# A change to a kernel

A Trainium2 kernel in raw Bass. Each change is traced through the code before it is run; then its result is given, and at the end why.

## The inputs

From the reference program:

~~~python
kernel_name = 'mk_gnn_ffn_d1_gnn_r8_6712c6'
~~~

The reference program's inputs, by name, type and shape:

~~~text
x: float32 [12500, 256]
src: int32 [200000]
dst: int32 [200000]
edge_weight: float32 [200000]
L0_gnn_W: float32 [256, 256]
L0_gnn_b: float32 [256]
L0_ffn_W_gat: float32 [256, 16]
L0_ffn_att_src: float32 [4, 4]
L0_ffn_att_dst: float32 [4, 4]
L0_ffn_b_gat: float32 [16]
L0_ffn_ln_gamma: float32 [16]
L0_ffn_ln_beta: float32 [16]
L0_ffn_W1: float32 [4, 256, 512]
L0_ffn_b1: float32 [4, 512]
L0_ffn_W2: float32 [4, 512, 256]
L0_ffn_b2: float32 [4, 256]
L0_ffn_edge_index: int32 [2, 131072]
~~~

## The kernel

This version passes the check below. Parts that the changes do not touch are left out, as marked.

~~~python
from contextlib import ExitStack
import concourse.bass as bass
from concourse import mybir
F32 = mybir.dt.float32
BF16 = mybir.dt.bfloat16
I32 = mybir.dt.int32
ALU = mybir.AluOpType
ACT = mybir.ActivationFunctionType
AX_X = mybir.AxisListType.X
ds = bass.ds
P = 128
NODES = 12500
FEAT = 256
TILES = -(-NODES // P)
NPAD = TILES * P
FULL_TILES = NODES // P
LAST_ROWS = NODES - FULL_TILES * P
CH = 7
CHUNKS = TILES // CH
# ... lines 20 to 28 left out
HALVES = FEAT // P
GEDGES = 131072
# ... lines 31 to 37 stand in the diff
HID = 2 * FEAT
HE = HEADS * EXPERTS
FB = HID // P
# ... lines 41 to 46 stand in the diff
BIG = 1.5e38
SLOPE = 0.2
class Shared:
    pass
class Count:
    def __init__(self, eng, sem, start=0):
        self.eng, self.sem, self.n = eng, sem, start
    def inc(self, ins):
        self.n += 1
        return ins.then_inc(self.sem, 1)
    def done(self, ins):
        self.inc(ins)
        self.eng.wait_ge(self.sem, self.n)
def build(nc, x, src, dst, edge_weight, W, b, W_gat, att_src, att_dst, b_gat, gamma, beta,
# ... lines 61 to 64 left out
    feats = dram("feats", (NPAD, FEAT))
    m.x1_dram = dram("x1_dram", (NPAD, FEAT))
    m.y_dram = dram("y_dram", (NPAD, EXPERTS, FEAT))
    m.row_dram = dram("row_dram", (NPAD, ROWF))
    m.adst_dram = dram("adst_dram", (NPAD, HEADS))
    m.adst_first = dram("adst_first", (GEDGES, HEADS))
    m.state_dram = dram("state_dram", (GEDGES, STATE))
    with ExitStack() as top:
        def sem(name):
            return top.enter_context(nc.semaphore(name))
        def keep(name, shape, dt=F32):
            return top.enter_context(nc.sbuf_tensor(name, shape, dt))
        m.ident = keep("ident", [P, P])
        m.ones = keep("ones", [P, P])
        m.iota = keep("iota", [P, P])
        m.eps = keep("eps", [P, 1])
# ... lines 81 to 84 left out
        m.first_pos = keep("first_pos", [P, TILES], I32)
        m.last_pos = keep("last_pos", [P, TILES], I32)
        m.has_edges = keep("has_edges", [P, TILES])
        m.node_row = keep("node_row", [P, TILES, ROWF])
        m.node_dst = keep("node_dst", [P, TILES, HEADS])
        m.mean = keep("mean", [P, TILES])
        m.rstd = keep("rstd_all", [P, TILES])
        m.shift = keep("shift", [P, TILES])
# ... lines 93 to 96 left out
        with ExitStack() as part1:
            def sb(name, shape, dt=F32):
                return part1.enter_context(nc.sbuf_tensor(name, shape, dt))
# ... lines 100 to 103 left out
            m.step_tile = sb("step_tile", [P, STEPS], I32)
            m.step_code = sb("step_code", [P, STEPS], I32)
# ... lines 106 to 113 stand in the diff
            segment_softmax(nc, sem, m)
        combine(nc, sem, b_gat, gamma, beta, out, m)
def layernorm_and_plan(nc, sem, x, src, dst, ew, feats, m):
    with ExitStack() as ctx:
        def sb(name, shape, dt):
            return ctx.enter_context(nc.sbuf_tensor(name, shape, dt))
        XB = 4
# ... lines 121 to 124 left out
        rstd = sb("rstd", [P, XB, CH], F32)
        shift = sb("a_shift", [P, XB, CH], F32)
# ... lines 127 to 147 left out
        s_past = sem("a_past")
        s_var, s_std, s_norm = sem("a_var"), sem("a_std"), sem("a_norm")
        s_rcp = sem("a_reciprocal")
        s_v, s_t, s_ev = sem("a_statistics"), sem("a_turned"), sem("a_turn_read")
# ... lines 152 to 158 left out
        block = ctx.enter_context(nc.Block())
        @block.sync
        def _(sp):
            def load(n, k):
                if isinstance(n, int) and n == CHUNKS - 1:
                    sp.dma_start(xin[:, k, 0:CH - 1, :], x_tiles[:, n * CH:FULL_TILES, :]).then_inc(s_xin[k], 16)
                    sp.wait_ge(s_clear, 1)
                    sp.dma_start(xin[0:LAST_ROWS, k, CH - 1, :], x[FULL_TILES * P:NODES, :]).then_inc(s_xin[k], 16)
# ... lines 167 to 213 left out
            def deviation(n, k):
                act.wait_ge(s_var, n + 1)
                act.activation(rstd[:, k, :], mv[:, k, :, 1], ACT.Sqrt, bias=m.eps[:, 0:1]).then_inc(s_std, 1)
# ... lines 217 to 239 left out
        def _(v):
# ... lines 241 to 291 left out
            v.sem_inc(s_ev, 1)
# ... lines 293 to 308 left out
            v.sem_inc(s_ev, 1)
# ... lines 310 to 313 left out
            for n in range(CHUNKS // XB * XB, CHUNKS):
                if n == CHUNKS - 1:
                    v.wait_ge(s_norm, n - XB + 1)
                    v.memset(xin[:, n % XB, CH - 1, :], 0.0).then_inc(s_clear, 1)
# ... lines 318 to 320 left out
            v.wait_ge(s_norm, CHUNKS)
        @block.tensor
        def _(pe):
# ... lines 324 to 334 left out
            pe.wait_ge(s_ev, 4)
            for q in range(4):
# ... lines 337 to 343 stand in the diff
            return ctx.enter_context(nc.sbuf_tensor(name, shape, dt))
        def pb(name, cols=512):
            return ctx.enter_context(nc.psum_tensor(name, [P, cols], F32))
# ... lines 347 to 350 left out
        key_i = [m.seg_keep[:].bitcast(I32), m.src_sorted[:], key[2].bitcast(I32)]
        sign = sb("sign", [P, 2])
        shift_dn = sb("shift_dn", [P, P])
        lastd = sb("lastd", [P, 2])
        first = sb("first", [P, 2], I32)
# ... lines 356 to 359 left out
        zero_b = sb("b_zeros", [1, FEAT], BF16)
        sums = sb("sums", [P, FEAT])
        sums_t = sb("sums_t", [P, FEAT])
        xs = sb("x_ring", [P, XS, FEAT])
        x1 = sb("x1", [P, 2, FEAT])
# ... lines 365 to 373 stand in the diff
        s_got = [sem(f"b_gathered{k}") for k in range(RING)]
        s_past = sem("b_past")
        s_rel, s_hot, s_mm = sem("b_rel"), sem("b_hot_ready"), sem("b_step_multiplied")
        s_s = sem("b_sort")
# ... lines 378 to 383 stand in the diff
        s_xin, s_x1o = sem("b_x_loaded"), [sem("b_x1_stored0"), sem("b_x1_stored1")]
        block = ctx.enter_context(nc.Block())
# ... lines 386 to 393 stand in the diff
            if k >= 11:
                turned_keys.append(cur)
# ... lines 396 to 400 left out
                for _ in range(10):
                    cur = 1 - cur
# ... lines 403 to 408 stand in the diff
            sp.dma_start(key_i[1], edge_index[0, :].rearrange("(p j) -> p j", p=P)).then_inc(s_ei, 16)
# ... lines 410 to 415 stand in the diff
            for k in range(FB):
                sp.dma_start(m.w2[:, k, :, :], W2[:, k * P:(k + 1) * P, :].rearrange("e p n -> p e n")
                             ).then_inc(s_experts, 16)
            for e in range(EXPERTS):
                sp.dma_start(m.b2r[:, e, :], b2[e:e + 1, :].to_broadcast([P, FEAT])).then_inc(s_experts, 16)
# ... lines 421 to 426 stand in the diff
                    sp.sem_inc(s_ready, 1)
            for k in range(left):
# ... lines 429 to 434 stand in the diff
                for j in range(GT):
                    pool.indirect_dma_start(rows[:, g % RING, j, :], None, feats,
                                            bass.IndirectOffsetOnAxis(ap=m.src_t[:, g * GT + j:g * GT + j + 1], axis=0)
                                            ).then_inc(s_got[g % RING], 16)
            def refill(g):
                end = pool.value_load(m.group_end[0:1, g - RING:g - RING + 1], min_val=1, max_val=STEPS)
                pool.wait_ge(s_mm, end)
                pool.sem_inc(s_past, 1)
# ... lines 443 to 445 left out
            c = Count(pool, s_pc)
            c.inc(pool.memset(zero_b[:], 0.0))
# ... lines 448 to 460 stand in the diff
                if isinstance(d, int) and d == TILES - 1:
                    act.dma_start(xs[0:LAST_ROWS, slot, :], x[FULL_TILES * P:NODES, :]).then_inc(s_xin, 16)
                else:
                    act.dma_start(xs[:, slot, :], x[0:FULL_TILES * P, :].rearrange("(t p) f -> t p f", p=P)[
                        ds(d, 1), :, :].rearrange("t p f -> p (t f)")).then_inc(s_xin, 16)
            def tile(j, r):
# ... lines 467 to 473 left out
                if not real or 2 <= j < TILES + 2:
                    n = j - 2
                    if not real or n >= 2:
                        act.wait_ge(s_x1o[par], j * 8 - (16 + 8 * par))
                        act.sem_inc(s_past, 1)
# ... lines 479 to 481 left out
                    act.sem_inc(s_past, 1)
                    act.mul(m.mean[:, ds(n, 1)], m.mean[:, ds(n, 1)], -1.0 / FEAT).then_inc(s_a, 1)
# ... lines 484 to 486 left out
                    act.sem_inc(s_past, 1)
# ... lines 488 to 494 left out
                t.then_inc(s_evac, 1)
                if not real or j + 2 <= TILES:
                    act.wait_ge(s_xin, j * 16 + 32)
                if not real or j + 2 < TILES:
                    load(j + 2, (r + 2) % XS)
            act.sem_inc(s_evac, 1)
            act.wait_ge(s_w, 16 * 3)
            load(0, 0)
            act.wait_ge(s_xin, 16)
            load(1, 1)
            act.wait_ge(s_wt, 1)
            act.copy(w_t[:], psX[:, :].rearrange("p (k o) -> p k o", k=HALVES)).then_inc(s_wte, 1)
            for j in range(XS):
                tile(j, j)
            LOOPED = (TILES - 3) // XS
# ... lines 510 to 517 stand in the diff
        def _(pe):
            pe.wait_ge(s_w, 16 * 3)
            for k in range(HALVES):
                for o in range(HALVES):
                    t = pe.transpose(psX[:, k * FEAT + o * P:k * FEAT + (o + 1) * P],
# ... lines 523 to 529 stand in the diff
                pe.wait_ge(s_evac, d + 1)
                for k in range(HALVES):
# ... lines 532 to 547 left out
            def step(s, r):
# ... lines 549 to 555 left out
                with pe.If((code & 1) == 1):
                    d = pe.value_load(m.step_tile[0:1, ds(s, 1)], min_val=0, max_val=TILES - 1)
# ... lines 558 to 581 stand in the diff
        @block.vector
        def _(v):
            c = Count(v, s_s)
            def one_hots(s, r, first=False):
                g = v.value_load(m.step_group[0:1, ds(s, 1)], min_val=0, max_val=GROUPS - 1)
                if not first:
                    v.wait_ge(s_mm, s - (XS - 1))
                v.tensor_scalar(rel[:, r, :], m.dst_t[:, ds(g * GT, GT)], m.step_base[:, ds(s, 1)], None,
                                ALU.subtract).then_inc(s_rel, 1)
                v.wait_ge(s_rel, s + 1)
                for j in range(GT):
                    t = v.tensor_scalar(hot[:, r, j, :], m.iota[:], rel[:, r, j:j + 1],
                                        m.ew_t[:, ds(g * GT + j, 1)], ALU.is_equal, ALU.mult)
# ... lines 595 to 604 stand in the diff
                c.done(v.tensor_scalar(sign[:, 0:1], sign[:, 0:1], -2.0, 1.0, ALU.mult, ALU.add))
            def flip(buf, k, col_bits):
# ... lines 607 to 629 left out
            def columns(buf, bits):
                for bit in range(bits - 1, -1, -1):
                    buf = exchange(buf, bit)
                return buf
            def take(buf, n):
                v.wait_ge(s_turned, n)
                c.done(v.tensor_copy(key[buf], psT[:]))
                return buf
            def sort_piece(n, buf):
# ... lines 639 to 641 left out
                else:
                    k, back = 11 + (n - 10) // 2, (n - 10) % 2
                    if back:
                        buf = columns(take(1 - buf, n - 9), 10)
                    else:
                        buf = take(1 if buf != 1 else 0, n - 9)
                        flip(buf, k, 10)
                        buf = columns(buf, k - 10)
                if 9 <= n < PIECES - 1:
                    v.sem_inc(s_turn, 1)
                return buf
            def sort_end(buf):
# ... lines 654 to 668 left out
                v.sem_inc(s_turn, 1)
# ... lines 670 to 672 left out
                c.done(v.tensor_reduce(m.link[:, 1:2], m.seg_keep[:], AX_X, ALU.min))
# ... lines 674 to 740 stand in the diff
    def pb(what, shape):
        return ctx.enter_context(nc.psum_tensor(f"{name}_{what}", shape, F32))
# ... lines 743 to 751 left out
    psY = pb("ps_y_turned", [P, HALVES, N2])
    s_x, s_yn, s_ty, s_yt = (sem(f"{name}_{w}") for w in ("x_loaded", "normed", "y_turned", "yt_ready"))
# ... lines 754 to 758 left out
    s_past = sem(f"{name}_past")
    def scalar_pair(act, u, more, between={}):
# ... lines 761 to 763 left out
        def normalise(n):
            act.wait_ge(s_x, n * 16 + 16)
            act.sem_inc(s_past, 1)
            for t in range(2):
                q = act.activation(yn[:, t, :], xl[:, t, :], ACT.Identity,
                                   scale=m.rstd[:, ds((first + n) * 2 + t, 1)],
# ... lines 770 to 774 left out
        def out_of_psum(n):
            act.wait_ge(s_ty, n + 1)
            act.copy(yt[:, ds(n % 2, 1), :, :], psY[:]).then_inc(s_yt, 1)
# ... lines 778 to 820 left out
    def tensor_pair(pe, u, more, between=None):
# ... lines 822 to 888 left out
def gather_and_experts(nc, sem, edge_index, m):
    with ExitStack() as ctx:
        def sb(name, shape, dt):
            return ctx.enter_context(nc.sbuf_tensor(name, shape, dt))
        GB, SLOTS = 16, 4
# ... lines 894 to 897 left out
        yt = sb("d_yt", [P, 2, HALVES, N2], F32)
# ... lines 899 to 922 stand in the diff
        s_st = [sem(f"d_stored{e}") for e in range(EXPERTS)]
        s_pc = sem("d_pool_const")
# ... lines 925 to 937 stand in the diff
                             ).then_inc(s_mv[k], 16)
            with sp.Fori(0, BATCHES // SLOTS) as i:
                for k in range(SLOTS):
                    move(i, k)
            for k in range(SLOTS):
# ... lines 943 to 957 stand in the diff
                    pool.wait_ge(s_mv[k], n // SLOTS * 16)
                for j in range(GB):
                    pool.indirect_dma_start(got[:, k, j, 0:ROWF], None, m.row_dram,
                                            bass.IndirectOffsetOnAxis(
                                                ap=m.src_sorted[:, n * GB + j:n * GB + j + 1], axis=0)
# ... lines 963 to 987 stand in the diff
                act.dma_start(xd[:, k, :, :], m.x1_dram.rearrange("(t p) f -> p t f", p=P)[:, ds(i * 2, 2), :]
                              ).then_inc(s_x[k], 16)
            def hidden(n, e, first=False):
                for q in range(2):
# ... lines 992 to 994 left out
                    for f in range(2):
                        t = act.activation(hid[:, e % 2, 2 * q + f, :], psL[(e % 2) * 2 + q][:, f, :], ACT.Gelu,
                                           bias=b1c[:, e, 2 * q + f:2 * q + f + 1])
# ... lines 998 to 1002 left out
            def pair(i, k, first=False, last=False):
                for e in range(EXPERTS):
                    hidden(i * EXPERTS + e, e, first=first and e < 2)
                    if e == 0 and not last:
                        load(i + 2, k)
                    if e >= 1:
                        store(i * EXPERTS + (e - 1), e - 1, i)
                    elif not first:
                        store(i * EXPERTS - 1, EXPERTS - 1, i - 1)
# ... lines 1012 to 1017 left out
            pair(EARLY_PAIRS - 2, 1, last=True)
            pair(EARLY_PAIRS - 1, 0, last=True)
# ... lines 1020 to 1030 stand in the diff
                for q in range(2):
                    if not first:
# ... lines 1033 to 1056 left out
            def pair(i, k, first=False):
                for e in range(EXPERTS):
                    if e == 2 and not (isinstance(i, int) and i == EARLY_PAIRS - 1):
                        turn(i + 1)
                    layer1(i, k, i * EXPERTS + e, e, first=first and e < 2)
                    if e >= 1:
# ... lines 1063 to 1084 stand in the diff
            pair(EARLY_PAIRS - 1, 0)
# ... lines 1086 to 1108 stand in the diff
                    v.wait_ge(s_st[e], i * 16)
                v.tensor_tensor(yo[:, e, :, :], psO[e % 2][:], b2r[:, e:e + 1, :].to_broadcast([P, 2, FEAT]),
                                ALU.add).then_inc(s_yo, 1)
            def normalise(i, k):
                v.wait_ge(s_x[k], (i // 2) * 16 + 16 if isinstance(i, int) else i * 8 + (16 - 8 * k))
                if not isinstance(i, int) or i >= 1:
                    v.wait_ge(s_ty, i)
                for t in range(2):
                    o = v.tensor_scalar(yn[:, t, :], xd[:, k, t, :], m.mean[:, ds(i * 2 + t, 1)],
                                        m.rstd[:, ds(i * 2 + t, 1)], ALU.subtract, ALU.mult)
                o.then_inc(s_yn, 1)
# ... lines 1120 to 1161 stand in the diff
            pair(EARLY_PAIRS - 1, 0)
def segment_softmax(nc, sem, m):
    with ExitStack() as ctx:
        def sb(name, shape, dt=F32):
            return ctx.enter_context(nc.sbuf_tensor(name, shape, dt))
# ... lines 1167 to 1178 left out
        psE = ctx.enter_context(nc.psum_tensor("e_turn", [P, 512], F32))
        psT, psB = psE[:, 0:2 * P], psE[:, 2 * P:3 * P]
        lane = late_experts(nc, sem, ctx, m, "scan", EARLY_PAIRS, SCAN_PAIRS)
        s_ad, s_af = sem("e_adst"), sem("e_adst_first")
        s_v, s_t, s_a, s_ask, s_go = sem("e_vector"), sem("e_turned"), sem("e_scalar"), sem("e_ask_pe"), sem("e_ask_act")
        s_st = sem("e_stored")
        s_fin = sem("e_states_ready")
# ... lines 1186 to 1188 left out
        block = ctx.enter_context(nc.Block())
        @block.sync
        def _(sp):
            sp.dma_start(adst, m.adst_first.rearrange("(p j) h -> p j h", p=P)).then_inc(s_ad, 16)
            for q in range(SPANS):
                sp.wait_ge(s_fin, q + 1)
                sp.dma_start(m.state_dram.rearrange("(p j) c -> p j c", p=P)[:, q * SPAN:(q + 1) * SPAN, :],
                             states[:, q * SPAN:(q + 1) * SPAN, :]).then_inc(s_st, 16)
            sp.wait_ge(s_st, 16 * SPANS)
        @block.gpsimd
        def _(pool):
            pool.indirect_dma_start(adfirst[:], None, m.adst_dram,
                                    bass.IndirectOffsetOnAxis(ap=m.dst_first[:], axis=0)).then_inc(s_af, 16)
        @block.scalar
        def _(act):
            lane.scalar(act, 0, 1)
            act.wait_ge(s_go, 1)
            act.activation(decay[:], decay[:], ACT.Exp).then_inc(s_a, 1)
            act.activation(by_head(states[:, :, HE:ROWF]), e[:], ACT.Exp).then_inc(s_a, 1)
            act.wait_ge(s_go, 2)
            act.activation(tail[:, 1, 0:HEADS], tail[:, 1, 0:HEADS], ACT.Exp).then_inc(s_a, 1)
            lane.scalar(act, 1, SCAN_PAIRS)
            lane.wait_stored(act, SCAN_PAIRS)
        @block.tensor
        def _(pe):
            def turn(n, w):
                pe.wait_ge(s_ask, 2 * n + 1)
                for k in range(2):
                    t = pe.transpose(psT[0:w, k * P:(k + 1) * P], tail[:, k, 0:w], m.ident[:])
                t.then_inc(s_t, 1)
                pe.wait_ge(s_ask, 2 * n + 2)
                pe.transpose(psB[:, 0:w], carried[0:w, 0:P], m.ident[0:w, 0:w]).then_inc(s_t, 1)
            lane.tensor_pair(pe, None, True)
            lane.tensor_pair(pe, 0, True, lambda: turn(0, HEADS))
            lane.tensor_pair(pe, 1, True)
            lane.tensor_pair(pe, 2, True, lambda: turn(1, ROWF))
            lane.tensor(pe, 3, SCAN_PAIRS)
# ... lines 1226 to 1300 left out
def combine(nc, sem, b_gat, gamma, beta, out, m):
    with ExitStack() as ctx:
        def sb(name, shape, dt=F32):
            return ctx.enter_context(nc.sbuf_tensor(name, shape, dt))
        T = TILES
        SLOTS = 10
        ROUNDS = PAIRS // SLOTS
        REST = PAIRS - ROUNDS * SLOTS
        PART = [0, 2 * SLOTS, 4 * SLOTS, T]
# ... lines 1310 to 1330 left out
        s_v, s_go, s_a = sem("f_vector"), sem("f_ask_act"), sem("f_act")
# ... lines 1332 to 1337 left out
        block = ctx.enter_context(nc.Block())
# ... lines 1339 to 1380 left out
        def _(pool):
            pool.memset(ns[:], 0.0).then_inc(s_clear, 1)
            pool.wait_ge(s_clear, 1)
            for part in range(PARTS):
                for t in range(PART[part], PART[part + 1]):
                    pool.indirect_dma_start(ns[:, t, :], None, m.state_dram,
                                            bass.IndirectOffsetOnAxis(ap=m.last_pos[:, t:t + 1], axis=0),
                                            bounds_check=GEDGES - 1, oob_is_err=False).then_inc(s_got[part], 16)
# ... lines 1389 to 1395 left out
            def deviation(n):
                a, b = PART[n], PART[n + 1]
                act.wait_ge(s_go, 3 * n + 2)
                act.activation(one[:, 1, a:b], one[:, 1, a:b], ACT.Sqrt, bias=m.eps[:, 0:1]).then_inc(s_a, 1)
# ... lines 1400 to 1414 left out
        def _(pe):
            lane.tensor(pe, 0, PAIRS - LATE)
# ... lines 1417 to 1481 left out
            def pair(i, k, base):
                v.wait_ge(s_in[k], i * 32 + 32)
                for n in range(2 * EXPERTS):
                    e, t = n // 2, n % 2
                    if n >= 2:
                        v.wait_ge(s_v, (i * SLOTS + k) * LINKS + (base + n - 1))
                    q = v.scalar_tensor_tensor(xs[:, k, t, :], ys[:, k, t, e, :],
                                               sc[:, ds(i * (2 * SLOTS) + (2 * k + t), 1), e],
                                               xs[:, k, t, :], ALU.mult, ALU.add)
                    if n < LINKS:
                        q.then_inc(s_v, 1)
                q.then_inc(s_done, 1)
# ... lines 1494 to 1523 left out
~~~

## The check

Each version is built for the chip and then run in the instruction-level simulator with its race detector on. The run must end, and the outputs must be finite and agree with the reference within bounds. A version can fail by a data race, a semaphore race, a deadlock, NaN or inf, wrong values, a read of memory that it has not written, or a refusal by the build. The simulator fills memory that was never written with NaN and refuses most reads of bytes that still belong to an earlier tile. The race detector takes semaphore waits and drains, with what follows from them, as order. Queue order serves between TensorE's matmuls and transposes, except in the row-tile case below; on another engine it does not order a compute instruction's write after an earlier compute instruction's read, whatever the distance. It also counts as data races, when nothing orders them, two engines on one PSUM bank and 32-partition quadrant, reads included; two matmuls from different row tiles of one tiling mode into one bank and quadrant; and two Pool instructions in which different Q7 cores both read or both write the same 16 partitions, the cores being counted from each operand's start partition. A wait on an engine's compute instruction covers its earlier compute instructions. Most reads of SBUF or PSUM bytes last written under another tensor's name are refused, padding included.

## Change 1, to the kernel above

~~~diff
--- before.py
+++ after.py
@@ -31,7 +31,7 @@
 GCOLS = GEDGES // P
 KEY_SHIFT = 14
 KEY_TOP = 1 << 28
-HCOLS = 32
+HCOLS = 16
 HPIECES = GCOLS // HCOLS
 STRIP = 4
 HEADS, EXPERTS = 4, 4
@@ -41,6 +41,8 @@
 PAIRS = TILES // 2
 N2 = 2 * P
 EARLY_PAIRS = 39
+TERMS = [0, 88, TILES]
+SPREAD_BEFORE = 22
 SCAN_PAIRS = 4
 ROWF = HE + HEADS
 STATE = HE + 2 * HEADS
@@ -106,8 +108,7 @@
             m.step_base = sb("step_base", [P, STEPS])
             m.group_end = sb("group_end", [P, GROUPS], I32)
             layernorm_and_plan(nc, sem, x, src, dst, edge_weight, feats, m)
-            weighted_sums(nc, sem, feats, edge_index, x, W, b, W_gat, W1, b1, W2, b2, m)
-            attention_terms(nc, sem, att_src, att_dst, m)
+            weighted_sums(nc, sem, feats, edge_index, x, W, b, W_gat, att_src, att_dst, W1, b1, W2, b2, m)
         with nc.sbuf_tensor("states", [P, GCOLS, STATE], F32) as states:
             m.states = states
             gather_and_experts(nc, sem, edge_index, m)
@@ -337,7 +338,11 @@
                 w = min(P, GROUPS - q * P)
                 t = pe.matmul(turn[:, 0, 0:STEPS], m.ones[0:w, :], passed[0:w, q, :], start=(q == 0), stop=(q == 3))
             t.then_inc(s_t, 1)
-def weighted_sums(nc, sem, feats, edge_index, x, W, b, W_gat, W1, b1, W2, b2, m):
+def spread(pool, m, t):
+    pool.indirect_dma_start(m.adst_first, bass.IndirectOffsetOnAxis(ap=m.first_pos[:, t:t + 1], axis=0),
+                            m.node_dst[:, t, :], None, bounds_check=GEDGES - 1, oob_is_err=False
+                            ).then_inc(m.s_sc, 16)
+def weighted_sums(nc, sem, feats, edge_index, x, W, b, W_gat, att_src, att_dst, W1, b1, W2, b2, m):
     XS = 4
     with ExitStack() as ctx:
         def sb(name, shape, dt=F32):
@@ -365,9 +370,24 @@
         xc = sb("xc", [P, FEAT])
         xc_t = sb("xc_t", [P, FEAT])
         squares = sb("squares", [P, FEAT])
+        lo = sb("lo", [P, GCOLS], BF16)
+        hi = sb("hi", [P, GCOLS], BF16)
+        hot_lo = sb("hot_lo", [P, 2, HCOLS, P], BF16)
+        hot_hi = sb("hot_hi", [P, 2, HCOLS, TILES], BF16)
+        di = hot_lo[:].rearrange("p n a b -> p (n a b)").bitcast(I32)[:, 0:GCOLS]
+        iota_b = sb("iota_b", [P, P], BF16)
+        before = sb("before", [P, P])
+        cnt = sb("cnt", [P, TILES])
+        tot = sb("tot", [P, TILES])
+        pos = sb("pos", [P, 2, TILES])
+        att = sb("att", [P, 2, HE])
+        prod = sb("prod", [P, TILES, HE])
+        zeros = sb("zeros", [P, 512])
+        std = sb("std_all", [P, TILES])
         psA = pb("node_sums", 1024)
         psT = pb("turned", GCOLS)
-        psS, psX, psY, psH = pb("sums_turned"), pb("x1_product"), pb("xc_turned"), pb("h_product")
+        psTS, psX, psH, psC = pb("sums_and_xc_turned"), pb("x1_product"), pb("h_product"), pb("counts")
+        psS, psY = psTS[:, 0:FEAT], psTS[:, FEAT:2 * FEAT]
         s_ei = sem("b_edge_index")
         s_experts = sem("b_expert_weights")
         s_ready = sem("b_rows_ready")
@@ -378,6 +398,10 @@
         s_turn, s_turned = sem("b_turn_ask"), sem("b_turned")
         s_pc = sem("b_pool_const")
         s_w, s_wt, s_wte = sem("b_weights"), sem("b_w_turned"), sem("b_w_ready")
+        s_hh, s_hm, s_cnt, s_pos = sem("b_hist_hot"), sem("b_hist"), sem("b_counts_read"), sem("b_positions")
+        s_std, s_row, s_fin = sem("b_std"), sem("b_terms_ready"), sem("b_rows_stored")
+        s_zo = sem("b_zeros_stored")
+        m.s_sc = sem("first_terms_scattered")
         s_tile = sem("b_tile_summed")
         s_evac = sem("b_tile_out_of_psum")
         s_a = sem("b_scalar")
@@ -386,8 +410,10 @@
         full_rounds = GROUPS // RING
         left = GROUPS - full_rounds * RING
         QUADS = STEPS // XS
-        PIECES = 24
-        CUT = [1 + (QUADS - 1) * n // (PIECES + 9) for n in range(PIECES + 1)] + [QUADS]
+        PIECES, UNITS = 24, 33
+        COUNTED = 16
+        PER = HPIECES // COUNTED
+        CUT = [1 + (QUADS - 1) * n // UNITS for n in range(UNITS + 1)]
         assert STEPS % XS == 0 and TILES % 2 == 0 and full_rounds % 2 == 0 and RING == 8
         turned_keys, cur = [], 2
         for k in range(1, 18):
@@ -403,6 +429,7 @@
             else:
                 for _ in range(k):
                     cur = 1 if cur == 2 else 1 - cur
+        PC = 13
         @block.sync
         def _(sp):
             sp.dma_start(key_i[0], edge_index[1, :].rearrange("(p j) -> p j", p=P)).then_inc(s_ei, 16)
@@ -410,6 +437,9 @@
             sp.dma_start(w_raw[:], W.rearrange("(o p) i -> p o i", p=P)).then_inc(s_w, 16)
             sp.dma_start(wg[:], W_gat.rearrange("(k p) c -> p k c", p=P)).then_inc(s_w, 16)
             sp.dma_start(brow[:], b.rearrange("(a n) -> a n", a=1)).then_inc(s_w, 16)
+            for n, a in enumerate((att_src, att_dst)):
+                sp.dma_start(att[:, n, :], a.rearrange("(o h) e -> o (h e)", o=1).to_broadcast([P, HE])
+                             ).then_inc(s_w, 16)
             for k in range(HALVES):
                 sp.dma_start(m.w1[:, k, :, :], W1[:, k * P:(k + 1) * P, :].rearrange("e p n -> p e n")
                              ).then_inc(s_experts, 16)
@@ -421,6 +451,10 @@
             with nc.allow_non_contiguous_dma(reason="a bias of 8 KB, once"):
                 for e in range(EXPERTS):
                     sp.dma_start(m.b1c[:, e, :], b1[e, :].rearrange("(k p) -> p k", p=P)).then_inc(s_experts, 16)
+            sp.wait_ge(s_pc, PC)
+            flat = m.adst_first.rearrange("(q p n) c -> q p (n c)", q=8, p=P)
+            for q in range(8):
+                sp.dma_start(flat[q], zeros[:]).then_inc(s_zo, 16)
             with sp.Fori(1, full_rounds + 1) as i:
                 for k in range(RING):
                     sp.wait_ge(s_got[k], i * (16 * GT))
@@ -429,6 +463,13 @@
                 sp.wait_ge(s_got[k], (full_rounds + 1) * 16 * GT)
                 sp.sem_inc(s_ready, 1)
             sp.wait_ge(s_experts, 16 * (HALVES + FB + 2 * EXPERTS))
+            sp.wait_ge(s_zo, 16 * 8)
+            for q in range(len(TERMS) - 1):
+                for n, (d, t) in enumerate(((m.row_dram, m.node_row), (m.adst_dram, m.node_dst))):
+                    sp.wait_ge(s_row, 2 * q + n + 1)
+                    sp.dma_start(d.rearrange("(p t) c -> p t c", p=P)[:, TERMS[q]:TERMS[q + 1], :],
+                                 t[:, TERMS[q]:TERMS[q + 1], :]).then_inc(s_fin, 16)
+            sp.wait_ge(s_fin, 16 * 2 * (len(TERMS) - 1))
         @block.gpsimd
         def _(pool):
             def gather(g):
@@ -448,13 +489,25 @@
             c.inc(pool.memset(shift_dn[:], 0.0))
             c.inc(pool.iota(sign[:, 1:2], pattern=[[0, 1]], base=0, channel_multiplier=1,
                             allow_small_or_imprecise_dtypes=True))
+            c.inc(pool.iota(iota_b[:], pattern=[[1, P]], base=0, channel_multiplier=0,
+                            allow_small_or_imprecise_dtypes=True))
+            c.inc(pool.memset(before[:], 1.0))
+            c.inc(pool.memset(zeros[:], 0.0))
             pool.wait_ge(s_pc, c.n)
             for t in (sums, sums_t, xc, xc_t, xs[:, 2:XS, :]):
                 c.inc(pool.memset(t[:], 0.0))
             c.inc(pool.affine_select(out=shift_dn[:], in_=shift_dn[:], compare_op=ALU.not_equal, fill=1.0,
                                      base=1, pattern=[[-1, P]], channel_multiplier=1))
+            c.inc(pool.affine_select(out=before[:], in_=before[:], compare_op=ALU.is_gt, fill=0.0, base=0,
+                                     pattern=[[1, P]], channel_multiplier=-1))
+            assert c.n == PC
             for g in range(RING, GROUPS):
                 refill(g)
+            pool.wait_ge(s_pos, 1)
+            pool.wait_ge(s_zo, 16 * 8)
+            pool.wait_ge(s_row, 2)
+            for t in range(SPREAD_BEFORE):
+                spread(pool, m, t)
         @block.scalar
         def _(act):
             def load(d, slot):
@@ -510,8 +563,17 @@
             with act.Fori(1, LOOPED) as u:
                 for r in range(XS):
                     tile(u * XS + r, r)
+            def deviation(q):
+                a, b = TERMS[q], TERMS[q + 1]
+                act.activation(std[:, a:b], m.rstd[:, a:b], ACT.Sqrt, bias=m.eps[:, 0:1], scale=1.0 / FEAT
+                               ).then_inc(s_std, 1)
             for j in range(LOOPED * XS, TILES + 4):
+                if j == TERMS[1] + 4:
+                    act.wait_ge(s_evac, j + 1)
+                    deviation(0)
                 tile(j, j % XS)
+            act.wait_ge(s_evac, TILES + 5)
+            deviation(1)
             for par in range(2):
                 act.wait_ge(s_x1o[par], 16 * (TILES // 2))
         @block.tensor
@@ -523,7 +585,7 @@
                                      w_raw[:, o, k * P:(k + 1) * P], m.ident[:])
             t.then_inc(s_wt, 1)
             pe.wait_ge(s_wte, 1)
-            pe.wait_ge(s_pc, 9)
+            pe.wait_ge(s_pc, PC)
             def open_or_close(bank, start):
                 pe.matmul(psA[:, ds(bank * 512, FEAT)], zero_b[:, 0:P], zero_b[:], start=start, stop=not start)
             def stages(d):
@@ -558,24 +620,39 @@
                     open_or_close(d & 1, False)
                     stages(d)
                     open_or_close((d + 1) & 1, True)
+            def count(q):
+                pe.wait_ge(s_hh, q + 1)
+                for j in range(HCOLS):
+                    t = pe.matmul(psC[:, 0:TILES], hot_lo[:, q % 2, j, :], hot_hi[:, q % 2, j, :],
+                                  start=False, stop=False)
+                t.then_inc(s_hm, 1)
             open_or_close(0, True)
+            pe.matmul(psC[:, 0:TILES], zero_b[:, 0:P], zero_b[:, 0:TILES], start=True, stop=False)
             for r in range(XS):
                 step(r, r)
-            for n in range(PIECES):
+            for n in range(UNITS):
                 with pe.Fori(CUT[n], CUT[n + 1]) as u:
                     for r in range(XS):
                         step(u * XS + r, r)
+                if n < COUNTED:
+                    for q in range(PER):
+                        count(n * PER + q)
+                if n == COUNTED:
+                    pe.matmul(psC[:, 0:TILES], zero_b[:, 0:P], zero_b[:, 0:TILES], start=False, stop=True
+                              ).then_inc(s_hm, 1)
+                    pe.wait_ge(s_cnt, 1)
+                    pe.matmul(psC[:, P:P + TILES], m.ones[:], cnt[:], start=True, stop=True)
+                    pe.matmul(psC[:, 2 * P:2 * P + TILES], before[:], cnt[:], start=True, stop=True
+                              ).then_inc(s_hm, 1)
                 if n >= 9 and n < PIECES - 1:
                     pe.wait_ge(s_turn, n - 8)
                     for q in range(GCOLS // P):
                         t = pe.transpose(psT[:, q * P:(q + 1) * P], key[turned_keys[n - 9]][:, q * P:(q + 1) * P],
                                          m.ident[:])
                     t.then_inc(s_turned, 1)
-            pe.wait_ge(s_turn, PIECES - 9)
-            pe.matmul(psT[:, 0:2], shift_dn[:], lastd[:], start=True, stop=True).then_inc(s_turned, 1)
-            with pe.Fori(CUT[PIECES], CUT[PIECES + 1]) as u:
-                for r in range(XS):
-                    step(u * XS + r, r)
+                if n == PIECES - 1:
+                    pe.wait_ge(s_turn, PIECES - 9)
+                    pe.matmul(psT[:, 0:2], shift_dn[:], lastd[:], start=True, stop=True).then_inc(s_turned, 1)
             open_or_close(TILES & 1, False)
             for d in range(TILES, TILES + 4):
                 stages(d)
@@ -595,10 +672,14 @@
                 t.then_inc(s_hot, 1)
             def sort_init():
                 v.wait_ge(s_ei, 32)
+                c.done(v.tensor_scalar(di, key_i[0], P - 1, None, ALU.bitwise_and))
+                c.done(v.tensor_copy(lo[:], di))
+                c.done(v.tensor_scalar(di, key_i[0], 7, None, ALU.arith_shift_right))
+                c.done(v.tensor_copy(hi[:], di))
                 c.done(v.tensor_scalar(key_i[0], key_i[0], KEY_SHIFT, KEY_TOP, ALU.logical_shift_left,
                                        ALU.bitwise_or))
                 c.done(v.tensor_tensor(key_i[2], key_i[0], key_i[1], ALU.bitwise_or))
-                v.wait_ge(s_pc, 9)
+                v.wait_ge(s_pc, PC)
                 c.done(v.tensor_copy(m.dst_first[:], sign[:, 1:2]))
                 c.done(v.tensor_scalar(m.dst_first[:], m.dst_first[:], 1, None, ALU.bitwise_and))
                 c.done(v.tensor_copy(sign[:, 0:1], m.dst_first[:]))
@@ -674,67 +755,67 @@
                 v.wait_ge(s_turned, PIECES - 9)
                 c.done(v.tensor_tensor(m.link[:, 0:1], psT[:, 0:1], key[2][:, 0:1], ALU.is_equal))
                 c.done(v.memset(m.link[0:1, 0:1], 0.0))
+            def hots(q):
+                if q >= 2:
+                    v.wait_ge(s_hm, q - 1)
+                for part, wide, t in ((lo, P, hot_lo), (hi, TILES, hot_hi)):
+                    for a in range(0, HCOLS, STRIP):
+                        o = v.tensor_tensor(t[:, q % 2, a:a + STRIP, :],
+                                            iota_b[:, None, 0:wide].to_broadcast([P, STRIP, wide]),
+                                            part[:, q * HCOLS + a:q * HCOLS + a + STRIP][:, :, None].to_broadcast(
+                                                [P, STRIP, wide]), ALU.is_equal)
+                o.then_inc(s_hh, 1)
+            def positions():
+                v.wait_ge(s_hm, HPIECES + 1)
+                c.done(v.tensor_copy(cnt[:], psC[:, 0:TILES]))
+                v.sem_inc(s_cnt, 1)
+                v.wait_ge(s_hm, HPIECES + 2)
+                c.done(v.tensor_copy(tot[:], psC[:, P:P + TILES]))
+                c.done(v.tensor_tensor_scan(pos[:, 0, :], m.ones[:, 0:TILES], tot[:], 0.0, ALU.mult, ALU.add))
+                c.done(v.tensor_tensor(pos[:, 0, :], pos[:, 0, :], tot[:], ALU.subtract))
+                c.done(v.tensor_tensor(pos[:, 0, :], pos[:, 0, :], psC[:, 2 * P:2 * P + TILES], ALU.add))
+                c.inc(v.tensor_scalar(m.has_edges[:], cnt[:], 0.5, None, ALU.is_gt))
+                c.done(v.tensor_tensor(pos[:, 1, :], pos[:, 0, :], cnt[:], ALU.add))
+                c.done(v.tensor_scalar(cnt[:], m.has_edges[:], -4.0 * GEDGES, 4.0 * GEDGES, ALU.mult, ALU.add))
+                c.inc(v.tensor_tensor(m.first_pos[:], pos[:, 0, :], cnt[:], ALU.add))
+                c.done(v.scalar_tensor_tensor(m.last_pos[:], pos[:, 1, :], -1.0, cnt[:], ALU.add, ALU.add))
+                v.sem_inc(s_pos, 1)
+            def terms(q):
+                a, b = TERMS[q], TERMS[q + 1]
+                n = b - a
+                v.wait_ge(s_evac, b + 5)
+                c.inc(v.tensor_scalar(m.mean[:, a:b], m.mean[:, a:b], -1.0, None, ALU.mult))
+                v.wait_ge(s_std, q + 1)
+                c.done(v.reciprocal(m.rstd[:, a:b], std[:, a:b]))
+                c.inc(v.scalar_tensor_tensor(m.shift[:, a:b], m.mean[:, a:b], -1.0, m.rstd[:, a:b], ALU.mult, ALU.mult))
+                c.done(v.tensor_tensor(m.node_row[:, a:b, 0:HE], m.node_row[:, a:b, 0:HE],
+                                       m.rstd[:, a:b, None].to_broadcast([P, n, HE]), ALU.mult))
+                for k, o in enumerate((m.node_row[:, a:b, HE:ROWF], m.node_dst[:, a:b, :])):
+                    c.done(v.tensor_tensor(prod[:, 0:n, :], m.node_row[:, a:b, 0:HE],
+                                           att[:, k:k + 1, :].to_broadcast([P, n, HE]), ALU.mult))
+                    c.done(v.tensor_reduce(o, prod[:, 0:n, :].rearrange("p t (h e) -> p t h e", e=EXPERTS), AX_X,
+                                           ALU.add))
+                    v.sem_inc(s_row, 1)
             for r in range(XS):
                 one_hots(r, r, first=True)
             sort_init()
             buf = 2
-            for n in range(PIECES):
+            for n in range(UNITS):
                 with v.Fori(CUT[n], CUT[n + 1]) as u:
                     for r in range(XS):
                         one_hots(u * XS + r, r)
-                buf = sort_piece(n, buf)
-            sort_end(buf)
-            with v.Fori(CUT[PIECES], CUT[PIECES + 1]) as u:
-                for r in range(XS):
-                    one_hots(u * XS + r, r)
-def attention_terms(nc, sem, att_src, att_dst, m):
-    with ExitStack() as ctx:
-        def sb(name, shape, dt=F32):
-            return ctx.enter_context(nc.sbuf_tensor(name, shape, dt))
-        att = sb("att", [P, 2, HE])
-        prod = sb("prod", [P, 2, TILES, HE])
-        zeros = sb("zeros", [P, 512])
-        std = sb("std_all", [P, TILES])
-        s_std = sem("c_std")
-        s_att, s_v, s_row = sem("c_att"), sem("c_vector"), sem("c_rows_ready")
-        s_z, s_zo, s_fin = sem("c_zero"), sem("c_zero_stored"), sem("c_rows_stored")
-        block = ctx.enter_context(nc.Block())
-        @block.sync
-        def _(sp):
-            for n, a in enumerate((att_src, att_dst)):
-                sp.dma_start(att[:, n, :], a.rearrange("(o h) e -> o (h e)", o=1).to_broadcast([P, HE])
-                             ).then_inc(s_att, 16)
-            for n, (d, t) in enumerate(((m.row_dram, m.node_row), (m.adst_dram, m.node_dst))):
-                sp.wait_ge(s_row, n + 1)
-                sp.dma_start(d.rearrange("(p t) c -> p t c", p=P), t[:]).then_inc(s_fin, 16)
-            sp.wait_ge(s_fin, 32)
-        @block.gpsimd
-        def _(pool):
-            pool.memset(zeros[:], 0.0).then_inc(s_z, 1)
-        @block.scalar
-        def _(act):
-            act.activation(std[:], m.rstd[:], ACT.Sqrt, bias=m.eps[:, 0:1], scale=1.0 / FEAT).then_inc(s_std, 1)
-            act.wait_ge(s_z, 1)
-            flat = m.adst_first.rearrange("(q p n) c -> q p (n c)", q=8, p=P)
-            for q in range(8):
-                act.dma_start(flat[q], zeros[:]).then_inc(s_zo, 16)
-            act.wait_ge(s_zo, 16 * 8)
-        @block.vector
-        def _(v):
-            c = Count(v, s_v)
-            c.inc(v.tensor_scalar(m.mean[:], m.mean[:], -1.0, None, ALU.mult))
-            v.wait_ge(s_std, 1)
-            c.done(v.reciprocal(m.rstd[:], std[:]))
-            c.inc(v.scalar_tensor_tensor(m.shift[:], m.mean[:], -1.0, m.rstd[:], ALU.mult, ALU.mult))
-            c.done(v.tensor_tensor(m.node_row[:, :, 0:HE], m.node_row[:, :, 0:HE],
-                                   m.rstd[:, :, None].to_broadcast([P, TILES, HE]), ALU.mult))
-            v.wait_ge(s_att, 32)
-            for q, o in enumerate((m.node_row[:, :, HE:ROWF], m.node_dst[:])):
-                c.done(v.tensor_tensor(prod[:, q, :, :], m.node_row[:, :, 0:HE],
-                                       att[:, q:q + 1, :].to_broadcast([P, TILES, HE]), ALU.mult))
-                c.done(v.tensor_reduce(o, prod[:, q, :, :].rearrange("p t (h e) -> p t h e", e=EXPERTS), AX_X,
-                                       ALU.add))
-                v.sem_inc(s_row, 1)
+                if n < COUNTED:
+                    for q in range(PER):
+                        hots(n * PER + q)
+                if n == COUNTED:
+                    positions()
+                if n < PIECES:
+                    buf = sort_piece(n, buf)
+                if n == PIECES - 1:
+                    sort_end(buf)
+            v.wait_ge(s_w, 16 * 5)
+            for q in range(len(TERMS) - 1):
+                terms(q)
 def late_experts(nc, sem, ctx, m, name, first, pairs):
     def sb(what, shape):
         return ctx.enter_context(nc.sbuf_tensor(f"{name}_{what}", shape, F32))
@@ -899,24 +980,9 @@
         hid = sb("hid", [P, 2, FB, N2], F32)
         yo = sb("yo", [P, EXPERTS, 2, FEAT], F32)
         got = sb("got", [P, SLOTS, GB, STATE], F32)
-        lo = sb("lo", [P, GCOLS], BF16)
-        hi = sb("hi", [P, GCOLS], BF16)
-        hot_lo = sb("hot_lo", [P, HCOLS, P], BF16)
-        hot_hi = sb("hot_hi", [P, HCOLS, TILES], BF16)
-        di = hot_lo[:].rearrange("p a b -> p (a b)").bitcast(I32)[:, 0:2 * GCOLS].rearrange("p (n j) -> p n j", n=2)
-        iota_b = sb("iota_b", [P, P], BF16)
-        zero_b = sb("zero_b", [P, P], BF16)
-        before = sb("before", [P, P], F32)
-        cnt = sb("cnt", [P, TILES], F32)
-        tot = sb("tot", [P, TILES], F32)
-        pos = sb("pos", [P, 2, TILES], F32)
-        sidx = sb("sidx", [P, 2, CH], I32)
-        sdat = sb("sdat", [P, 2, CH, HEADS], F32)
         psL = [ctx.enter_context(nc.psum_tensor(f"d_hidden{n}", [P, 2, N2], F32)) for n in range(4)]
         psO = [ctx.enter_context(nc.psum_tensor(f"d_expert{n}", [P, 2, FEAT], F32)) for n in range(2)]
-        psC = ctx.enter_context(nc.psum_tensor("counts", [P, 512], F32))
         psY = ctx.enter_context(nc.psum_tensor("d_y_turned", [P, HALVES, N2], F32))
-        s_ei = sem("d_edges")
         s_x = [sem("d_x0"), sem("d_x1")]
         s_yn, s_ty, s_yt = sem("d_normed"), sem("d_y_turned"), sem("d_yt_ready")
         s_l1, s_hid, s_l2, s_yo = sem("d_l1"), sem("d_hidden_ready"), sem("d_l2"), sem("d_out_ready")
@@ -925,13 +991,9 @@
         s_got = [sem(f"d_gathered{k}") for k in range(SLOTS)]
         s_past = sem("d_past")
         s_mv = [sem(f"d_moved{k}") for k in range(SLOTS)]
-        s_v, s_hh, s_hm = sem("d_count_vector"), sem("d_hot"), sem("d_hist")
-        s_cnt, s_pos = sem("d_counts_read"), sem("d_positions")
-        s_sc, s_sd = [sem("d_scattered0"), sem("d_scattered1")], sem("d_scatter_staged")
         block = ctx.enter_context(nc.Block())
         @block.sync
         def _(sp):
-            sp.dma_start(di[:, 0, :], edge_index[1, :].rearrange("(p j) -> p j", p=P)).then_inc(s_ei, 16)
             def move(i, k):
                 sp.wait_ge(s_got[k], i * (16 * GB) + 16 * GB)
                 sp.dma_start(m.states[:, ds(i * (SLOTS * GB) + k * GB, GB), :], got[:, k, :, :]
@@ -943,15 +1005,10 @@
                 sp.wait_ge(s_mv[k], 16 * (BATCHES // SLOTS))
         @block.gpsimd
         def _(pool):
-            c = Count(pool, s_pc)
-            c.inc(pool.iota(iota_b[:], pattern=[[1, P]], base=0, channel_multiplier=0,
-                            allow_small_or_imprecise_dtypes=True))
-            c.inc(pool.memset(zero_b[:], 0.0))
-            c.inc(pool.memset(before[:], 1.0))
-            c.inc(pool.memset(got[:], 0.0))
-            pool.wait_ge(s_pc, c.n)
-            c.inc(pool.affine_select(out=before[:], in_=before[:], compare_op=ALU.is_gt, fill=0.0, base=0,
-                                     pattern=[[1, P]], channel_multiplier=-1))
+            pool.memset(got[:], 0.0).then_inc(s_pc, 1)
+            for t in range(SPREAD_BEFORE, TILES):
+                spread(pool, m, t)
+            pool.wait_ge(s_pc, 1)
             def batch(n):
                 k = n % SLOTS
                 if n >= SLOTS:
@@ -963,25 +1020,7 @@
                                             ).then_inc(s_got[k], 16)
             for n in range(BATCHES):
                 batch(n)
-            pool.wait_ge(s_pos, 1)
-            def spread(i, k, first=False):
-                if not first:
-                    pool.wait_ge(s_sc[k], i * (16 * CH))
-                pool.tensor_copy(sidx[:, k, :], m.first_pos[:, ds((i * 2 + k) * CH, CH)])
-                pool.tensor_copy(sdat[:, k, :, :], m.node_dst[:, ds((i * 2 + k) * CH, CH), :]).then_inc(s_sd, 1)
-                pool.wait_ge(s_sd, i * 2 + (k + 1))
-                pool.sem_inc(s_past, 1)
-                for j in range(CH):
-                    pool.indirect_dma_start(m.adst_first, bass.IndirectOffsetOnAxis(ap=sidx[:, k, j:j + 1], axis=0),
-                                            sdat[:, k, j, :], None, bounds_check=GEDGES - 1, oob_is_err=False
-                                            ).then_inc(s_sc[k], 16)
-            for k in range(2):
-                spread(0, k, first=True)
-            with pool.Fori(1, CHUNKS // 2) as i:
-                for k in range(2):
-                    spread(i, k)
-            for k in range(2):
-                pool.wait_ge(s_sc[k], 16 * CH * (CHUNKS // 2))
+            pool.wait_ge(m.s_sc, 16 * TILES)
         @block.scalar
         def _(act):
             def load(i, k):
@@ -1020,11 +1059,8 @@
             store(EARLY_PAIRS * EXPERTS - 1, EXPERTS - 1, EARLY_PAIRS - 1)
             for e in range(EXPERTS):
                 act.wait_ge(s_st[e], 16 * EARLY_PAIRS)
-        HLOOP = HPIECES // 2
         @block.tensor
         def _(pe):
-            pe.wait_ge(s_pc, 5)
-            pe.matmul(psC[:, 0:TILES], zero_b[:], zero_b[:, 0:TILES], start=True, stop=False)
             def layer1(i, k, n, e, first=False):
                 if e == 0:
                     pe.wait_ge(s_yt, i + 1)
@@ -1063,22 +1099,9 @@
                         layer2(i * EXPERTS + (e - 1), e - 1, first=first and e < 3)
                     elif not first:
                         layer2(i * EXPERTS - 1, EXPERTS - 1)
-            def count(q):
-                pe.wait_ge(s_hh, q + 1)
-                for j in range(HCOLS):
-                    t = pe.matmul(psC[:, 0:TILES], hot_lo[:, j, :], hot_hi[:, j, :], start=False, stop=False)
-                t.then_inc(s_hm, 1)
             turn(0)
             pair(0, 0, first=True)
-            with pe.Fori(0, HLOOP) as u:
-                for k in range(2):
-                    count(u * 2 + k)
-                    pair(u * 2 + (k + 1), (k + 1) % 2)
-            pe.matmul(psC[:, 0:TILES], zero_b[:], zero_b[:, 0:TILES], start=False, stop=True).then_inc(s_hm, 1)
-            pe.wait_ge(s_cnt, 1)
-            pe.matmul(psC[:, P:P + TILES], m.ones[:], cnt[:], start=True, stop=True)
-            pe.matmul(psC[:, 2 * P:2 * P + TILES], before[:], cnt[:], start=True, stop=True).then_inc(s_hm, 1)
-            with pe.Fori(HLOOP, (EARLY_PAIRS - 1) // 2 - 1) as u:
+            with pe.Fori(0, (EARLY_PAIRS - 1) // 2 - 1) as u:
                 for k in range(2):
                     pair(u * 2 + (k + 1), (k + 1) % 2)
             pair(EARLY_PAIRS - 2, 1)
@@ -1086,23 +1109,6 @@
             layer2(EARLY_PAIRS * EXPERTS - 1, EXPERTS - 1)
         @block.vector
         def _(v):
-            c = Count(v, s_v)
-            v.wait_ge(s_ei, 16)
-            c.done(v.tensor_scalar(di[:, 1, :], di[:, 0, :], P - 1, None, ALU.bitwise_and))
-            c.done(v.tensor_copy(lo[:], di[:, 1, :]))
-            c.done(v.tensor_scalar(di[:, 1, :], di[:, 0, :], 7, None, ALU.arith_shift_right))
-            c.done(v.tensor_copy(hi[:], di[:, 1, :]))
-            v.wait_ge(s_pc, 5)
-            def hots(q, n):
-                part, wide, t = ((lo, P, hot_lo), (hi, TILES, hot_hi))[n]
-                if n == 0 and not (isinstance(q, int) and q == 0):
-                    v.wait_ge(s_hm, q)
-                for a in range(0, HCOLS, STRIP):
-                    o = v.tensor_tensor(t[:, a:a + STRIP, :], iota_b[:, None, 0:wide].to_broadcast([P, STRIP, wide]),
-                                        part[:, ds(q * HCOLS + a, STRIP)][:, :, None].to_broadcast([P, STRIP, wide]),
-                                        ALU.is_equal)
-                if n == 1:
-                    o.then_inc(s_hh, 1)
             def outs(n, e, i, first=False):
                 v.wait_ge(s_l2, n + 1)
                 if not first:
@@ -1120,42 +1126,18 @@
             def out_of_psum(i, k):
                 v.wait_ge(s_ty, i + 1)
                 v.tensor_copy(yt[:, k, :, :], psY[:]).then_inc(s_yt, 1)
-            def pair(i, k, first=False, between=None, count=False):
+            def pair(i, k, first=False):
                 more = not (isinstance(i, int) and i == EARLY_PAIRS - 1)
                 if more:
                     normalise(i + 1, 1 - k)
                 for e in range(EXPERTS):
-                    if e == 3 and between:
-                        between()
                     outs(i * EXPERTS + e, e, i, first=first)
                     if e == 1 and more:
                         out_of_psum(i + 1, 1 - k)
-                    if count and e < 2:
-                        hots(i, e)
-            def positions():
-                v.wait_ge(s_hm, HPIECES + 1)
-                c.done(v.tensor_copy(cnt[:], psC[:, 0:TILES]))
-                v.sem_inc(s_cnt, 1)
-                v.wait_ge(s_hm, HPIECES + 2)
-                c.done(v.tensor_copy(tot[:], psC[:, P:P + TILES]))
-                c.done(v.tensor_tensor_scan(pos[:, 0, :], m.ones[:, 0:TILES], tot[:], 0.0, ALU.mult, ALU.add))
-                c.done(v.tensor_tensor(pos[:, 0, :], pos[:, 0, :], tot[:], ALU.subtract))
-                c.done(v.tensor_tensor(pos[:, 0, :], pos[:, 0, :], psC[:, 2 * P:2 * P + TILES], ALU.add))
-                c.inc(v.tensor_scalar(m.has_edges[:], cnt[:], 0.5, None, ALU.is_gt))
-                c.done(v.tensor_tensor(pos[:, 1, :], pos[:, 0, :], cnt[:], ALU.add))
-                c.done(v.tensor_scalar(cnt[:], m.has_edges[:], -4.0 * GEDGES, 4.0 * GEDGES, ALU.mult, ALU.add))
-                c.inc(v.tensor_tensor(m.first_pos[:], pos[:, 0, :], cnt[:], ALU.add))
-                c.done(v.scalar_tensor_tensor(m.last_pos[:], pos[:, 1, :], -1.0, cnt[:], ALU.add, ALU.add))
-                v.sem_inc(s_pos, 1)
             normalise(0, 0)
             out_of_psum(0, 0)
-            pair(0, 0, first=True, count=True)
-            with v.Fori(0, HLOOP - 1) as u:
-                for k in range(2):
-                    pair(u * 2 + (k + 1), 1 - k, count=True)
-            pair(HPIECES - 1, 1, count=True)
-            pair(HPIECES, 0, between=positions)
-            with v.Fori(HLOOP, (EARLY_PAIRS - 1) // 2 - 1) as u:
+            pair(0, 0, first=True)
+            with v.Fori(0, (EARLY_PAIRS - 1) // 2 - 1) as u:
                 for k in range(2):
                     pair(u * 2 + (k + 1), 1 - k)
             pair(EARLY_PAIRS - 2, 1)
~~~

### Trace

1. Hunks in order.
- Constants: HCOLS 32 to 16, so HPIECES = 1024/16 = 64; TERMS = [0, 88, 98]; SPREAD_BEFORE = 22.
- `attention_terms` goes and its work enters `weighted_sums`; a helper `spread` increments `m.s_sc`.
- New SBUF tensors lo, hi, hot_lo, hot_hi, iota_b, before, cnt, tot, pos, att, prod, zeros, std. PSUM: psS and psY become halves of psTS, and psC is added.
- New semaphores s_hh, s_hm, s_cnt, s_pos, s_std, s_row, s_fin, s_zo, m.s_sc.
- CUT now has 33 units.
- SP: two att loads on `s_w`, eight zero stores, row stores. Pool: three constants, one select, 22 scatters. ACT: `deviation`. PE: `count`. Vector: `hots`, `positions`, `terms`.
- Expert block: histogram removed, scatters 22 to 97 moved ahead of the batches.

2. PSUM banks. psA 1024 columns take 2, psT 1024 take 2, and psTS, psX, psH, psC take 4: eight in all. Does the shared psTS bank put PE and ACT on it at once? `stages(d)` opens with `pe.wait_ge(s_evac, d + 1)`, and ACT's tile ends with `t.then_inc(s_evac, 1)`. PE therefore runs after ACT's reads of the previous tile. The ACT wait that follows PE's writes lies in left-out lines. These transposes do not accumulate, so sharing the bank destroys no partial sum.

3. psC. One zero matmul with start=True opens it, 64 counts of 16 matmuls add to it, and a closing matmul raises s_hm to 65. Vector waits HPIECES + 1 = 65, copies, then increments s_cnt. PE waits on that before writing columns 128.. and 256.. and raising s_hm to 66. Vector waits 66. The start=True at 128 clears the bank's bits but not its data, and counting is over by then. No two engines meet there.

4. Slots of the histogram. hots(0) and hots(1) run free. hots(2) waits s_hm 1, which is count(0), the last reader of slot 0. hots(63) waits 62, which is count(61), slot 1. count(63) waits s_hh 64. `o.then_inc` sits on the last hot_hi write and covers the hot_lo writes. These match.

5. Could PE and Vector wait on each other? In unit n both do steps, then counts 4n..4n+3, then at n = 16 the positions, then the sort turn. For n = 0, Vector stops at hots(2) until count(0), and PE gets there once its steps have their one-hots. At n = 16 PE's s_cnt wait comes before its s_turn wait, and Vector runs `positions` before `sort_piece`. s_turn receives 14 increments from pieces 9 to 22 and one from `sort_end`, 15 = PIECES - 9. s_turned is 14 + 1 = 15. CUT[33] = 1 + (QUADS - 1) = QUADS. No cycle.

6. The s_pc constant. zero_b, shift_dn and sign give 3. iota_b, before and zeros give 6, and the pool waits for 6. Five memsets make 11 and two selects 13 = PC. SP, PE and Vector all wait 13 before touching zeros, before or iota_b. The in-place select on `before` follows the wait for 6.

7. di lies over the first 4096 bytes of hot_lo's 8192. Every sort_init use ends in `c.done` before hots(0), and the name is the same. Raw-bit AND and arithmetic shift act on int32. Values up to 127 are exact in bf16.

8. Semaphore s_w. SP now issues w_raw, wg, brow and then two att loads, each `.then_inc(s_w, 16)`, back to back with no wait between. The total is 80. Who waits? Vector has `v.wait_ge(s_w, 16 * 5)`, the full total. ACT still has `act.wait_ge(s_w, 16 * 3)` and PE still has `pe.wait_ge(s_w, 16 * 3)`; both lines are printed and no hunk touches them.

Can 48 be reached without the first three loads? The Trainium skill's DMA page says that completion is not FIFO per issuing engine, that HWDGE writes the remaining 16 − k increments at once, and that two DMAs in flight on one semaphore let a later one's increments fill an earlier one's count. brow, wg and both att loads can supply 64 while w_raw is still landing. Before the change 48 was the full total and could be met in one way only; now it can be met by any mix out of 80.

9. What follows. PE's next instruction is `pe.transpose(psX..., w_raw[:, o, ...])`, which may read w_raw before its load has landed. No other wait orders those loads before the transposes: `pe.wait_ge(s_pc, PC)` concerns Pool only and comes later. Could something hold back the att loads? Between the brow load and the loop over `(att_src, att_dst)` there is nothing, so the question stays open against the code. The surrounding code avoids this elsewhere: ACT puts `act.wait_ge(s_xin, 16)` between load(0, 0) and load(1, 1), so only one load is in flight.

10. Terms. deviation(0) at j = 92 waits s_evac 93 = 1 + 92 tiles. terms(0) waits b + 5 = 93 and touches columns 0 to 87. Later tiles appear to work on columns from 88, though the stage lines are partly left out. The last waits are 103 = 1 + 102. The Sqrt output reaches Vector through s_std 1 and 2. s_row gets four increments, matching SP's waits 1 to 4.

11. Scatters. The 22 early ones wait for s_pos 1, s_zo 128 and s_row 2, which covers columns below 88. The others come in the next block. m.s_sc totals 16·98 and is awaited in full. first_pos and node_dst live in the outer stack. The s_zo, s_fin and s_experts waits are each for their totals, so s_w is the only one left partial.

12. Space grows by about 29 KB per partition, and the total cannot be formed from the printed lines. Operands are legal: Pool and DMA touch no PSUM, and Vector takes at most one PSUM input, as in `pos + psC`.

13. Weighing. The histogram, sort, terms and scatters close. The unchanged 48 on s_w, now out of 80 from five concurrent loads, does not: different increments can meet it at the kernel's first PE and ACT waits in this block. The possible stale read of w_raw is the same fault's data side. The forecast is a semaphore race reported on s_w, with less weight on a report as a data race and on a space refusal.

Verdict before the run: it fails with a semaphore race (chance of passing: 14 in 100).

### Result

The version failed with a semaphore race.

~~~text
SemaphoreRace: Activation (I-9802) waits for semaphore $142 b_weights >= 48, which can be met by SP (I-728) (incremented it to 16), SP (I-729) (incremented it to 32), SP (I-730) (incremented it to 48) and also by SP (I-730) (incremented it to 48), SP (I-731) (incremented it to 64), SP (I-732) (incremented it to 80): on hardware the wait may pass after either.
~~~

## Trying a fix

Step 8 found this: Activation I-9802 waits for b_weights >= 48, which SP I-728 to I-730 or I-730 to I-732 can meet. A repair must keep the att loads off `s_w`, restoring 48 as its full total for ACT and PE alike; Vector needs their own count.

~~~diff
--- before.py
+++ after.py
@@ -402,4 +402,5 @@
         s_std, s_row, s_fin = sem("b_std"), sem("b_terms_ready"), sem("b_rows_stored")
         s_zo = sem("b_zeros_stored")
+        s_att = sem("b_att_loaded")
         m.s_sc = sem("first_terms_scattered")
         s_tile = sem("b_tile_summed")
@@ -440,5 +441,5 @@
             for n, a in enumerate((att_src, att_dst)):
                 sp.dma_start(att[:, n, :], a.rearrange("(o h) e -> o (h e)", o=1).to_broadcast([P, HE])
-                             ).then_inc(s_w, 16)
+                             ).then_inc(s_att, 16)
             for k in range(HALVES):
                 sp.dma_start(m.w1[:, k, :, :], W1[:, k * P:(k + 1) * P, :].rearrange("e p n -> p e n")
@@ -814,5 +815,5 @@
                 if n == PIECES - 1:
                     sort_end(buf)
-            v.wait_ge(s_w, 16 * 5)
+            v.wait_ge(s_att, 16 * 2)
             for q in range(len(TERMS) - 1):
                 terms(q)
~~~

With three increments of 16 left on `s_w`, the ACT and PE waits for 48 need all three weight loads. Vector waits for 32 on `s_att`, the total of the two att loads. One semaphore is added, while the change removed more than it brought, so the count should fit. The remaining risk is a fault that the first report hid, in the histogram, the terms or the left-out stage lines. Chance of passing: 80 in 100.

The patched version passed the check.

The pass confirms that 48 is again the full total of `s_w` and that `s_att` covers both `att` loads; the patched version was not run on a chip. The patch cures the fault and gives up nothing: all five loads stay back to back, and only Vector waits for the `att` pair. The try's sentence that a repair must keep the `att` loads off `s_w` was too strong. An SP wait for 48 before the `att` loads would also serve, but would hold them back; ACT and PE waits for 80 would serve too, but would make both engines wait for loads that they do not read. The PE side had no report of its own.

## Why change 1 failed

The deciding rule stands in the message ("on hardware the wait may pass after either") and in the Trainium skill's DMA page: completion is not FIFO per issuing engine, and loads in flight on one semaphore can fill each other's count. In the passing kernel the first three loads alone could supply the 48. A chip could be harmed: PE's first transposes read `w_raw`, which may not have landed; such a stale read was not run.

The trace in hindsight. The forecast was right, by the real cause, in steps 8 and 9. One false step: step 11, "s_w is the only one left partial". `act.wait_ge(s_xin, 16)` also stands below its semaphore's total, but the next load is issued only after it, so that count is safe. Recounts that hold: s_turn 15 in step 5, s_pc 3, 6, 11 and 13 in step 6, s_evac 93 and 103 in step 10. Step 12's 29 KB is 29,736 bytes.

Steps 2 and 10 rested partly on left-out lines. The patched version passes with the histogram, sort, terms, scatters and tensors unchanged, which settles those doubts for the check. Step 9's stale read of `w_raw` is gone too, since the `att` loads no longer count towards PE's 48.

To carry over. When a change adds DMAs to a semaphore that already has waiters, recompute every wait on it, on every engine: with all the loads in flight together, only the new full total shows that the earlier ones have landed. A semaphore of their own for the new loads leaves the old total valid.
